# A change to a kernel

A Trainium2 kernel in raw Bass. Each change is traced through the code before it is run; then its result is given, and at the end why.

## The inputs

From the reference program:

~~~python
kernel_name = 'mk_gnn_resnorm_d4_gnn_r8_5d72dd'
~~~

The reference program's inputs, by name, type and shape:

~~~text
x: float32 [6250, 128]
src: int32 [106250]
dst: int32 [106250]
edge_attr_32: float32 [106250, 32]
edge_type_8: int32 [106250]
L0_gnn_coeffs_t: float32 [3]
L0_gnn_lin_weight: float32 [3, 128, 128]
L0_gnn_lin_bias: float32 [3, 128]
L0_gnn_att_src: float32 [3, 1, 4, 32]
L0_gnn_att_dst: float32 [3, 1, 4, 32]
L1_gnn_W1: float32 [160, 256]
L1_gnn_b1: float32 [256]
L1_gnn_g1: float32 [256]
L1_gnn_be1: float32 [256]
L1_gnn_W2: float32 [256, 128]
L1_gnn_b2: float32 [128]
L1_gnn_Wu: float32 [256, 128]
L1_gnn_bu: float32 [128]
L1_gnn_gu: float32 [128]
L1_gnn_beu: float32 [128]
L2_gnn_W: float32 [8, 128, 128]
L2_gnn_bias_term: float32 [8, 128]
L2_gnn_gate_weight: float32 [8, 128, 1]
L2_gnn_gate_bias: float32 [8, 1]
L2_gnn_loop_weight: float32 [128, 128]
L3_gnn_W: float32 [128, 128]
L3_gnn_att_src: float32 [1, 4, 32]
L3_gnn_att_dst: float32 [1, 4, 32]
L3_gnn_bias: float32 [128]
L3_gnn_gamma: float32 [128]
L3_gnn_beta: float32 [128]
~~~

## The kernel

This version passes the check below. Parts that the changes do not touch are left out, as marked.

~~~python
import concourse.bass as bass
from concourse import mybir
import numpy as np
from collections import namedtuple
from contextlib import ExitStack, contextmanager
F32 = mybir.dt.float32
I32 = mybir.dt.int32
ALU = mybir.AluOpType
ACT = mybir.ActivationFunctionType
AX = mybir.AxisListType
MAX_OVER_PARTITIONS = bass.bass_isa.ReduceOp.max
P = 128
F = 128
H = 4
C = F // H
HID = 2 * F
ED = 32
R = 8
T = 8
STACK = P // 32
GE = T * P
HOT_ON_ACT = 3
RING = 8
HALF = 4
ONE, AS = F, F + 1
TAB = AS + 2 * H
SUMS = AS + H
# ... lines 28 to 33 left out
Step = namedtuple("Step", "n slot visit group col base")
def shapes_of(n, e):
# ... lines 36 to 39 left out
    ng = -(-e // (GE * HALF)) * HALF
    return Shapes(n, e, nt, nt * P, nt * P + P, ng, nb, nbatch, nb * P)
def wait(eng, sem, value):
    if isinstance(value, int) and value <= 0:
        return
    eng.wait_ge(sem, value)
# ... lines 46 to 63 left out
def short(st):
    return st.slot % HALF, st.visit * (RING // HALF) + st.slot // HALF
# ... lines 66 to 83 left out
class Net:
    def __init__(self, nc, ctx, sh, ins, out):
        self.nc, self.ctx, self.sh, self.ins, self.out = nc, ctx, sh, ins, out
        self.phases = 0
        def sb(name, shape, dt=F32):
            return ctx.enter_context(nc.sbuf_tensor(name, shape, dt))
# ... lines 90 to 100 left out
        self.iota_row = sb("iota_row", [P, P])
        self.iota_col = sb("iota_col", [P, 1])
# ... lines 103 to 114 left out
        self.mlp_table = dram("mlp_table", (sh.NP, HID))
# ... lines 116 to 118 left out
def phase(net, names, rings=()):
# ... lines 120 to 128 left out
    with ExitStack() as ctx:
        def sb(name, shape, dt=F32):
            return ctx.enter_context(nc.sbuf_tensor(name + tag, shape, dt))
        def ps(name, shape):
            return ctx.enter_context(nc.psum_tensor(name + tag, shape, F32))
        scope = namedtuple("Scope", ["sb", "ps", "block"] + list(sems))
        with nc.Block() as block:
            yield scope(sb, ps, block, **sems)
    nc.clear_and_free_semaphores(handles)
    nc.all_engine_barrier()
def tiled(ap, n, width):
    return ap.unsqueeze(2).broadcast_to([P, n, width])
def over_tiles(ap, n, width):
    return ap.unsqueeze(1).broadcast_to([P, n, width])
# ... lines 143 to 147 left out
def norm_factors(nc, s, n, scale, shift, six, work):
# ... lines 149 to 154 left out
    dve.tensor_tensor(square, apart, apart, ALU.mult)
    dve.drain()
    dve.scalar_tensor_tensor(var, square, F / 4.0, var, ALU.mult, ALU.add)
    dve.drain()
    dve.tensor_scalar(var, var, 1.0 / F, EPS, ALU.mult, ALU.add)
# ... lines 160 to 163 left out
    dve.tensor_tensor(square, scale, scale, ALU.mult)
    dve.drain()
    dve.scalar_tensor_tensor(square, square, -0.5, var, ALU.mult, ALU.mult)
    dve.drain()
    dve.scalar_tensor_tensor(scale, square, 1.5, scale, ALU.add, ALU.mult)
    dve.drain()
    dve.scalar_tensor_tensor(shift, mean2, -0.5, scale, ALU.mult, ALU.mult)
# ... lines 171 to 181 left out
def normalise_on_dve(nc, sh, out, buf, scale, shift, i):
    for t in range(sh.NB):
        tile = i * sh.NB + t
        last = nc.vector.tensor_scalar(one_tile(out, tile), one_tile(buf, tile), scale[:, bass.ds(tile, 1)],
                                       shift[:, bass.ds(tile, 1)], ALU.mult, ALU.add)
    return last
def prepare(net):
# ... lines 189 to 192 left out
    with phase(net, names) as s:
# ... lines 194 to 215 left out
        pt = s.ps("pt", [P, 2, P])
        pf = s.ps("pf", [P, 512])
        pr = s.ps("pr", [P, 512])
        pb = s.ps("pb", [P, 512])
        LOADS = 19
        @s.block.sync
        def _(sp):
            loads = [
# ... lines 224 to 228 left out
                (att3[:, 0:1], a["L3_gnn_att_src"].rearrange("q h c -> (q h c)").unsqueeze(1)),
                (att3[:, 1:2], a["L3_gnn_att_dst"].rearrange("q h c -> (q h c)").unsqueeze(1)),
                (heads[:, :], a["heads"]),
                (bcols[:, :], a["L0_gnn_lin_bias"].rearrange("b o -> o b")),
                (brow3[:, :, :], a["L0_gnn_lin_bias"].unsqueeze(0)),
                (net.ident[:, :], a["ident"]),
                (net.iota_row[:, :], a["iota"].partition_broadcast(P)),
                (net.iota_col[:, :], a["iota"].unsqueeze(1)),
# ... lines 237 to 239 left out
                (net.base_i[:, :], a["dst_first"].unsqueeze(0)),
                (slow_i[:, :], a["window_starts"].partition_broadcast(P)),
                (net.ones_row[:, :], a["ones"].unsqueeze(0)),
# ... lines 243 to 253 left out
        def _(dve):
            dve.wait_ge(s.loaded, 16 * LOADS)
            def mixed(out, parts):
                nc.vector.tensor_scalar(out, parts[0], mix[0:out.shape[0], 0:1], None, ALU.mult)
                for b in (1, 2):
                    dve.drain()
                    nc.vector.scalar_tensor_tensor(out, parts[b], mix[0:out.shape[0], b:b + 1], out, ALU.mult, ALU.add)
# ... lines 261 to 273 left out
            for l in range(2):
                for k in range(2):
                    nc.vector.tensor_scalar(fold[:, l, k * H:k * H + H], heads[:, :], acol[:, l, k:k + 1], None, ALU.mult)
# ... lines 277 to 283 left out
            for l in range(2):
                nc.vector.tensor_copy(net.gat_w[l][:, AS:AS + 2 * H], pf[:, 16 * l:16 * l + 2 * H])
            nc.vector.tensor_copy(row[:, 0, AS:AS + 2 * H], pf[0:1, 64:64 + 2 * H])
            nc.vector.memset(row[:, :, ONE:ONE + 1], 1.0)
            nc.vector.scalar_tensor_tensor(net.rel_i[:, :, :].rearrange("p g t -> p (g t)"), src_i[:, :, :].rearrange("p g t -> p (g t)"),
                                           float(R), typ_i[:, :, :].rearrange("p g t -> p (g t)"), ALU.mult, ALU.add)
# ... lines 290 to 297 left out
            nc.vector.tensor_tensor(rel[:, :, :], dst_i[:, :, :], tiled(net.fast_base[:, :], sh.NG, T), ALU.subtract)
# ... lines 299 to 304 left out
            nc.vector.tensor_scalar(worst[:, 1:2], worst[:, 1:2], -1.0, None, ALU.mult)
# ... lines 306 to 346 left out
def gat_tables(net, layer, keep_self):
# ... lines 348 to 350 left out
    with phase(net, names) as s:
# ... lines 352 to 359 left out
        px = [s.ps(f"px{k}", [P, 8, P]) for k in range(2)]
        ph = s.ps("ph", [P, 8, 2 * P])
# ... lines 362 to 372 left out
        def _(pe):
            def multiply(i, k):
                pe.wait_ge(s.xt_ready, i + 1)
                for q, half in enumerate(halves(sh)):
                    wait(pe, s.evacuated, 2 * i - 1 + q)
                    for t in range(half.start, half.stop):
# ... lines 379 to 383 left out
        def _(dve):
            nc.vector.memset(zeros[:, :], 0.0)
            dve.drain().then_inc(s.zero_done, 1)
            def evacuate(i, k):
# ... lines 388 to 390 left out
                for q, half in enumerate(halves(sh)):
                    dve.wait_ge(s.half_product, 2 * i + q + 1)
                    nc.vector.tensor_tensor(tab[:, k, half, :], ph[:, half, 0:TAB], over_tiles(net.gat_row[:, layer, :], half.stop - half.start, TAB), ALU.add).then_inc(s.evacuated, 1)
                dve.drain().then_inc(s.tab_done, 1)
                nc.vector.tensor_copy(net.att[:, bass.ds(i * sh.NB, sh.NB), :], tab[:, k, :, AS:TAB])
# ... lines 396 to 400 left out
            nc.vector.tensor_scalar(most[:, H:2 * H], most[:, H:2 * H], -1.0, None, ALU.mult)
# ... lines 402 to 404 left out
            nc.vector.tensor_tensor(work[:, :, :], net.att[:, :, H:2 * H], over_tiles(most_all[:, 0:H], sh.NT, H), ALU.add)
# ... lines 406 to 410 left out
            nc.vector.scalar_tensor_tensor(net.adc[:, :, H:2 * H], work[:, :, :], SLOPE, work[:, :, :], ALU.mult, ALU.max)
# ... lines 412 to 433 left out
def segment_max(net, keep_self):
# ... lines 435 to 437 left out
    with phase(net, names) as s:
        idx = s.sb("idx", [P, T], I32)
        drow = s.sb("drow", [P, GE], I32)
        rows = s.sb("rows", [P, T, TAB])
        away = s.sb("away", [P, GE])
        cand = s.sb("cand", [P, GE])
# ... lines 444 to 446 left out
        iota_base = s.sb("iota_base", [P, 1])
        p_as = s.ps("p_as", [P, GE])
# ... lines 449 to 453 left out
        def _(sp):
            def body():
                with sp.Fori(0, sh.NG) as g:
# ... lines 457 to 459 left out
                    sp.dma_start(drow[:, :], a["dst_rows"][bass.ds(g, 1), :].rearrange("g e -> (g e)").partition_broadcast(P)).then_inc(s.loaded, 16)
# ... lines 461 to 465 left out
        def _(pool):
            def body():
                with pool.Fori(0, sh.NG) as g:
                    pool.wait_ge(s.loaded, (g + 1) * 32)
                    pool.sem_inc(s.pool_passed, 1)
                    for t in range(T):
                        pool.indirect_dma_start(
                            out=rows[:, t, :], out_offset=None, in_=net.gat_table[:, :],
                            in_offset=bass.IndirectOffsetOnAxis(ap=idx[:, t:t + 1], axis=0),
                        ).then_inc(s.gathered, 16)
            where_wide(pool, body)
        @s.block.tensor
        def _(pe):
            def body():
                with pe.Fori(0, sh.NG) as g:
                    pe.wait_ge(s.gathered, (g + 1) * 16 * T)
                    for h in range(H):
                        wait(pe, s.head_done, g * H + h)
                        for t in range(T):
                            last = nc.tensor.matmul(p_as[:, t * P:(t + 1) * P], rows[:, t, AS + h:AS + h + 1].broadcast_to([P, P]),
                                                    net.ident[:, :], start=True, stop=True)
                        last.then_inc(s.spread_over, 1)
            where_wide(pe, body)
        @s.block.vector
        def _(dve):
            def body():
                nc.vector.memset(most[:, :, :], -BIG)
                dve.drain()
                with dve.Fori(0, sh.NG) as g:
                    dve.wait_ge(s.loaded, (g + 1) * 32)
                    for h in range(H):
                        dve.wait_ge(s.spread_over, g * H + h + 1)
                        dve.sem_inc(s.dve_passed, 1)
                        with dve.Fori(0, sh.NT) as k:
                            nc.vector.tensor_tensor(iota_base[:, :], net.iota_col[:, :], net.slow_base[:, bass.ds(k, 1)], ALU.add)
                            dve.drain()
                            nc.vector.tensor_scalar(away[:, :], drow[:, :], iota_base[:, 0:1], -BIG, ALU.not_equal, ALU.mult)
                            dve.drain()
                            nc.vector.tensor_tensor(cand[:, :], away[:, :], p_as[:, :], ALU.add)
                            dve.drain()
                            nc.vector.tensor_reduce(best[:, :], cand[:, :], AX.X, ALU.max)
                            dve.drain()
                            nc.vector.tensor_tensor(most[:, bass.ds(k, 1), h], most[:, bass.ds(k, 1), h], best[:, :], ALU.max)
                            dve.drain()
                        dve.drain().then_inc(s.head_done, 1)
                if keep_self:
                    nc.vector.tensor_tensor(most[:, :, :], most[:, :, :], net.att[:, :, 0:H], ALU.max)
                    dve.drain()
                nc.vector.tensor_scalar(most[:, :, :], most[:, :, :], -BIG / 4, None, ALU.max)
                dve.drain()
                nc.vector.tensor_tensor(work[:, :, :], most[:, :, :], net.adc[:, :, 0:H], ALU.add)
                dve.drain()
                nc.vector.scalar_tensor_tensor(net.adc[:, :, H:2 * H], work[:, :, :], SLOPE, work[:, :, :], ALU.mult, ALU.max)
                dve.drain().then_inc(s.c_done, 1)
            where_wide(dve, body)
def pick(eng, net, program):
    if net.only is not None:
        program(net.only)
        return
    fits = eng.value_load(net.fits[0:1, 0:1], min_val=0, max_val=1)
    with eng.If(fits == 1):
        program(True)
    with eng.Else():
        program(False)
def window(eng, net, st, fast):
    if not fast:
        return st.base
    return eng.value_load(net.base_i[0:1, bass.ds(st.group, 1)], min_val=0, max_val=net.sh.NP - 1)
def base_column(net, st, fast):
    table = net.fast_base if fast else net.slow_base
    return table[:, bass.ds(st.col, 1)]
def edge_pass(net, kind):
    nc, sh, a = net.nc, net.sh, net.ins
    gat, mlp, rel = (kind == k for k in ("gat", "mlp", "rel"))
    names = ["always", "weights_in", "onehot", "turned_onehot", "adc_gathered", "logits", "weights_ready",
             "messages", "summed", "sums_copied", "sums_turned", "added", "edge_product", "pre",
             "scaled", "hidden", "index_in", "w1e_zero", "deviation", "onehot_rest", "pool_passed", "sp_passed"]
    width = TAB if gat else HID if mlp else F
    rings = ["operands_in", "gathered"]
    with phase(net, names, rings) as s:
        idx = s.sb("idx", [P, T], I32)
        dsts = s.sb("dsts", [P, T], I32)
        rows = s.sb("rows", [P, RING, T, width])
        reld = s.sb("reld", [P, T])
        hot = s.sb("hot", [P, HALF, T, P])
        if gat:
# ... lines 552 to 564 stand in the diff
            w1em = s.sb("w1em", [P, 1])
            gamma = s.sb("gamma", [P, HID])
            beta = s.sb("beta", [P, HID])
            junk = s.sb("junk", [P, T, HID])
            stats = s.sb("stats", [P, RING, 2, T])
            eps = s.sb("eps", [P, 1])
# ... lines 571 to 578 stand in the diff
        def depth(fast, k):
            return k if fast else 1
        @s.block.sync
        def _(sp):
            def load(st, fast):
                half, _ = short(st)
                if gat:
                    wait(sp, s.turned_onehot, st.n - depth(fast, HALF) + 1)
                    wait(sp, s.adc_gathered, st.n - depth(fast, HALF) + 1)
                if mlp:
                    wait(sp, s.edge_product, 2 * (st.n - depth(fast, HALF) + 1))
                if not fast:
                    wait(sp, s.onehot, st.n)
                    wait(sp, s.summed, st.n)
                    wait(sp, s.gathered[0], st.n * 16 * T)
                    sp.sem_inc(s.sp_passed, 1)
                    sp.dma_start(idx[:, :], indices[:, bass.ds(st.group, 1), :].rearrange("p g t -> p (g t)")).then_inc(s.index_in, 16)
                    sp.dma_start(dsts[:, :], a["dst_cols"][bass.ds(st.group, 1), :, :].rearrange("g p t -> p (g t)")).then_inc(s.operands_in[half], 16)
                if gat:
                    first = window(sp, net, st, fast)
                    sp.dma_start(drow[:, half, :], a["dst_rows"][bass.ds(st.group, 1), :].rearrange("g e -> (g e)").partition_broadcast(P)).then_inc(s.operands_in[half], 16)
                    sp.dma_start(adw[:, half, :], net.adc_table[bass.ds(first, P), :]).then_inc(s.operands_in[half], 16)
                if mlp:
                    sp.dma_start(eat[:, half, :, :], a["edge_t"][bass.ds(st.group, 1), :, :, :].rearrange("g k h e -> k (g h) e")).then_inc(s.operands_in[half], 16)
            if mlp:
                sp.wait_ge(s.w1e_zero, 1)
                for j in range(STACK):
                    sp.dma_start(w1e[j * ED:(j + 1) * ED, j, :], a["L1_gnn_W1"][F:F + ED, :]).then_inc(s.weights_in, 16)
                sp.dma_start(gamma[:, :], a["L1_gnn_g1"].partition_broadcast(P)).then_inc(s.weights_in, 16)
                sp.dma_start(beta[:, :], a["L1_gnn_be1"].partition_broadcast(P)).then_inc(s.weights_in, 16)
            pick(sp, net, lambda fast: drive(sp, sh, [(lambda st: load(st, fast), [0])], fast))
        def operands(fast):
            return (32 if gat else 16 if mlp else 0) + (0 if fast else 16)
        def wait_operands(eng, st, fast):
            half, visit = short(st)
            wait(eng, s.operands_in[half], (visit + 1) * operands(fast))
        @s.block.gpsimd
        def _(pool):
            def gather(st, fast):
                if not fast:
                    pool.wait_ge(s.index_in, (st.n + 1) * 16)
                wait(pool, s.summed, st.n - depth(fast, RING) + 1)
                pool.sem_inc(s.pool_passed, 1)
                of = net.rel_i if rel else net.src_i
                for t in range(T):
                    pool.indirect_dma_start(
                        out=rows[:, st.slot, t, :], out_offset=None, in_=table[:, :],
                        in_offset=bass.IndirectOffsetOnAxis(ap=of[:, st.group, t:t + 1] if fast else idx[:, t:t + 1], axis=0),
                    ).then_inc(s.gathered[st.slot], 16)
            pick(pool, net, lambda fast: drive(pool, sh, [(lambda st: gather(st, fast), [0])], fast))
        @s.block.vector
        def _(dve):
            def one_hot(st, fast):
                k, half = st.slot % 2, st.slot % HALF
                wait_operands(dve, st, fast)
                wait(dve, s.summed, st.n - depth(fast, HALF) + 1)
                if fast:
                    away = net.reld[:, st.group, 0:by_dve]
                else:
# ... lines 638 to 649 stand in the diff
                dve.wait_ge(s.gathered[st.slot], (st.visit + 1) * 16 * T)
                wait(dve, s.weights_ready, st.n - depth(fast, 2) + 1)
                zk = z[:, k, :].rearrange("p (t h) -> p t h", h=H)
                z2k = z2[:, k, :].rearrange("p (t h) -> p t h", h=H)
                nc.vector.tensor_tensor(zk, rows[:, st.slot, :, AS:AS + H], p_adc[k][:, :, 0:H], ALU.add)
                dve.drain()
                nc.vector.scalar_tensor_tensor(z2[:, k, :], z[:, k, :], SLOPE, z[:, k, :], ALU.mult, ALU.max)
                dve.drain()
                nc.vector.tensor_tensor(zk, z2k, p_adc[k][:, :, H:2 * H], ALU.subtract)
                dve.drain()
                nc.vector.tensor_scalar(z[:, k, :], z[:, k, :], 0.0, None, ALU.min).then_inc(s.logits, 1)
# ... lines 661 to 667 stand in the diff
                for half in range(2):
                    dve.wait_ge(s.edge_product, 2 * st.n + half + 1)
                    tt = slice(half * T // 2, (half + 1) * T // 2)
                    nc.vector.tensor_tensor(rows[:, st.slot, tt, :], rows[:, st.slot, tt, :], p_pre[half][:, :, :], ALU.add).then_inc(s.pre, 1)
            def scale(st, fast):
                dve.wait_ge(s.deviation, st.n + 1)
# ... lines 674 to 682 stand in the diff
                if gat:
                    dve.wait_ge(s.sums_turned, st.n + 1)
                    part, dpart = net.acc[:, 0, bass.ds(first, P)], net.den[:, bass.ds(first, P)]
                    nc.vector.tensor_tensor(part, part, p_turn[k][:, 0:P], ALU.add)
                    nc.vector.tensor_tensor(dpart, dpart, p_turn[k][0:1 + H, P:2 * P], ALU.add)
                elif mlp:
                    dve.wait_ge(s.summed, st.n + 1)
                    part = net.acc[:, :, bass.ds(first, P)]
                    nc.vector.tensor_tensor(part, part, p_sum[k][:, :, :], ALU.add)
                else:
                    dve.wait_ge(s.summed, st.n + 1)
                    part = net.acc[:, 0, bass.ds(first, P)]
                    nc.vector.tensor_tensor(part, part, p_sum[k][:, 0:P], ALU.add)
                dve.drain().then_inc(s.added, 1)
            if mlp:
                nc.vector.memset(eps[:, :], EPS)
                nc.vector.tensor_scalar(minus_iota[:, :], net.iota_row[:, :], -1.0, None, ALU.mult)
# ... lines 700 to 705 stand in the diff
                    nc.vector.tensor_reduce(mean, block, AX.X, ALU.add)
                    dve.drain()
                    nc.vector.tensor_scalar(mean, mean, -1.0 / HID, None, ALU.mult)
# ... lines 709 to 714 stand in the diff
                    return lambda *steps: stage(*steps, fast)
                if gat:
                    stages = [(of(logits), [1]), (of(one_hot), [0]), (of(weigh), [1]), (of(add), [2])]
                    if not fast:
                        stages = [(of(one_hot), [0]), (of(logits), [0]), (of(weigh), [0]), (of(add), [0])]
                elif mlp:
                    stages = [(of(one_hot), [0]), (of(pre), [0]), (of(add), [3]), (of(scale), [1])]
                    if not fast:
                        stages = [(of(one_hot), [0]), (of(pre), [0]), (of(scale), [0]), (of(add), [0])]
                else:
                    stages = [(of(one_hot), [0]), (of(add), [1])]
                drive(dve, sh, stages, fast)
            pick(dve, net, program)
        @s.block.scalar
        def _(act):
# ... lines 730 to 736 stand in the diff
                wait(act, s.sums_turned, st.n - depth(fast, 2) + 1)
                nc.scalar.copy(sums[:, k, :], p_sum[k][:, 0:SUMS]).then_inc(s.sums_copied, 1)
            def square(st, fast):
                k = st.slot % 2
                wait(act, s.scaled, st.n - depth(fast, RING) + 1)
                for t in range(T):
                    if t % (T // 2) == 0:
                        act.wait_ge(s.pre, 2 * st.n + t // (T // 2) + 1)
                    nc.scalar.activation(junk[:, t, :], rows[:, st.slot, t, :], ACT.Square, accum_out=stats[:, st.slot, 0, t:t + 1])
                act.drain()
                nc.scalar.activation(stats[:, st.slot, 0, :], stats[:, st.slot, 0, :], ACT.Sqrt, scale=1.0 / HID, bias=eps[:, 0:1]).then_inc(s.deviation, 1)
            def one_hot(st, fast):
                act.wait_ge(s.onehot, st.n + 1)
                half = st.slot % HALF
                for t in range(by_dve, T):
                    nc.scalar.activation(hot[:, half, t, :], minus_iota[:, :], ACT.Abs, bias=net.reld[:, st.group, t:t + 1] if fast else reld[:, t:t + 1])
                act.drain()
                rest = hot[:, half, by_dve:T, :]
                nc.scalar.activation(rest, rest, ACT.Relu, scale=-1.0, bias=1.0).then_inc(s.onehot_rest, 1)
            def gelu(st, fast):
                k = st.slot % 2
                act.wait_ge(s.scaled, st.n + 1)
                nc.scalar.activation(rows[:, st.slot, :, :], rows[:, st.slot, :, :], ACT.Gelu).then_inc(s.hidden, 1)
            def program(fast):
                def of(stage):
                    return lambda *steps: stage(*steps, fast)
                if gat:
                    stages = [(of(weights), [1]), (of(copy_sums), [1])]
                else:
                    stages = [(of(one_hot), [0]), (of(square), [0]), (of(gelu), [1 if fast else 0])]
                drive(act, sh, stages, fast)
            if not rel:
                pick(act, net, program)
        @s.block.tensor
        def _(pe):
            def spread_adc(st, fast):
                k, half = st.slot % 2, st.slot % HALF
                pe.wait_ge(s.turned_onehot, st.n + 1)
                wait_operands(pe, st, fast)
                wait(pe, s.logits, st.n - depth(fast, 2) + 1)
                for t in range(T):
                    last = nc.tensor.matmul(p_adc[k][:, t, 0:2 * H], hot_t[:, k, t * P:(t + 1) * P], adw[:, half, :], start=True, stop=True)
                last.then_inc(s.adc_gathered, 1)
            def edges(st, fast):
                ring = st.slot % HALF
                wait_operands(pe, st, fast)
                for half in range(2):
                    wait(pe, s.pre, 2 * st.n - 1 + half if fast else 2 * st.n)
                    for j in range(T // 2):
                        last = nc.tensor.matmul(p_pre[half][:, j, :], eat[:, ring, half, :], w1e[:, j, :], start=True, stop=True)
                    last.then_inc(s.edge_product, 1)
            def add_up(st, fast):
                k, half = st.slot % 2, st.slot % HALF
                if gat:
                    pe.wait_ge(s.messages, st.n + 1)
                    wait(pe, s.sums_copied, st.n - depth(fast, 2) + 1)
                    for t in range(T):
                        last = nc.tensor.matmul(p_sum[k][:, 0:SUMS], hot[:, half, t, :], rows[:, st.slot, t, 0:SUMS], start=(t == 0), stop=(t == T - 1))
                elif mlp:
                    pe.wait_ge(s.hidden, st.n + 1)
                    pe.wait_ge(s.onehot_rest, st.n + 1)
                    wait(pe, s.added, st.n - depth(fast, 2) + 1)
                    for b in range(2):
                        for t in range(T):
                            last = nc.tensor.matmul(p_sum[k][:, b, :], rows[:, st.slot, t, b * F:(b + 1) * F], hot[:, half, t, :], start=(t == 0), stop=(t == T - 1))
                else:
                    pe.wait_ge(s.onehot, st.n + 1)
                    pe.wait_ge(s.gathered[st.slot], (st.visit + 1) * 16 * T)
                    wait(pe, s.added, st.n - depth(fast, 2) + 1)
                    for t in range(T):
                        last = nc.tensor.matmul(p_sum[k][:, 0:P], rows[:, st.slot, t, :], hot[:, half, t, :], start=(t == 0), stop=(t == T - 1))
                last.then_inc(s.summed, 1)
            def turn(st, fast):
                k = st.slot % 2
                pe.wait_ge(s.sums_copied, st.n + 1)
                wait(pe, s.added, st.n - depth(fast, 2) + 1)
                nc.tensor.transpose(p_turn[k][:, 0:P], sums[:, k, 0:F], net.ident[:, :])
                nc.tensor.transpose(p_turn[k][0:1 + H, P:2 * P], sums[:, k, ONE:SUMS], net.ident[:, :]).then_inc(s.sums_turned, 1)
            def program(fast):
                def of(stage):
                    return lambda *steps: stage(*steps, fast)
                if gat:
# ... lines 819 to 828 left out
def gat_finish(net, last):
# ... lines 830 to 832 left out
    with phase(net, names) as s:
# ... lines 834 to 846 left out
        pa = [s.ps(f"pa{k}", [P, 8, P]) for k in range(2)]
        pd = [s.ps(f"pd{k}", [P, 8, 64]) for k in range(2)]
# ... lines 849 to 852 left out
        def _(sp):
            if not last:
                return
            for k, name in enumerate(("bias", "gamma", "beta")):
# ... lines 857 to 870 left out
        def _(pool):
# ... lines 872 to 874 left out
            with pool.Fori(0, sh.NBATCH) as i:
                own = net.h_self[:, bass.ds(i * nb, nb), :].rearrange("p t (h c) -> p t h c", c=C)
                nc.gpsimd.tensor_tensor(own, own, e[:, bass.ds(i * nb, nb), :].unsqueeze(3).broadcast_to([P, nb, H, C]), ALU.mult).then_inc(s.self_done, 1)
        @s.block.scalar
        def _(act):
            if last:
                act.wait_ge(s.self_logits, 1)
                nc.scalar.activation(e[:, :, :], e[:, :, :], ACT.Exp).then_inc(s.self_weights, 1)
# ... lines 883 to 908 left out
        def _(dve):
            def by_head(ap):
                return ap.rearrange("p t (h c) -> p t h c", c=C)
            def per_head(ap):
                return ap.unsqueeze(3).broadcast_to([P, nb, H, C])
            if last:
                nc.vector.tensor_tensor(loop_logit[:, :, :], net.att[:, :, 0:H], net.adc[:, :, 0:H], ALU.add)
                dve.drain()
                nc.vector.scalar_tensor_tensor(e[:, :, :], loop_logit[:, :, :], SLOPE, loop_logit[:, :, :], ALU.mult, ALU.max)
# ... lines 918 to 922 left out
            def divide(i, k):
# ... lines 924 to 938 left out
                nc.vector.tensor_tensor(by_head(o[:, tiles, :]), by_head(sums), per_head(share[:, :, :]), ALU.mult)
                dve.drain().then_inc(s.used, 1)
                if last:
                    nc.vector.tensor_tensor(o[:, tiles, :], o[:, tiles, :], over_tiles(vec[:, 0, :], nb, F), ALU.add)
# ... lines 943 to 950 left out
            if last:
                norm_factors(nc, s, 1, scale[:, :], shift[:, :], six, work)
                with dve.Fori(0, sh.NBATCH) as i:
                    tiles = bass.ds(i * nb, nb)
                    dve.wait_ge(s.inner_normed, i + 1)
                    nc.vector.tensor_tensor(o[:, tiles, :], o[:, tiles, :], over_tiles(vec[:, 1, :], nb, F), ALU.mult)
                    dve.drain()
                    nc.vector.tensor_tensor(o[:, tiles, :], o[:, tiles, :], over_tiles(vec[:, 2, :], nb, F), ALU.add)
# ... lines 959 to 968 left out
def mlp_tables(net):
# ... lines 970 to 972 left out
    with phase(net, names) as s:
        w = s.sb("w1x", [P, HID])
        b = s.sb("b1", [P, HID])
# ... lines 976 to 978 left out
        tab = s.sb("tab", [P, 2, sh.NB, HID])
        px = [s.ps(f"px{k}", [P, 8, P]) for k in range(2)]
        ph = s.ps("ph", [P, 8, HID])
# ... lines 982 to 993 left out
        def _(pe):
            def multiply(i, k):
                pe.wait_ge(s.xt_ready, i + 1)
                for q, half in enumerate(halves(sh)):
                    wait(pe, s.evacuated, 2 * i - 1 + q)
                    for t in range(half.start, half.stop):
# ... lines 1000 to 1005 left out
        def _(dve):
            def evacuate(i, k):
                wait(dve, stored[k], uses_before(i, k) * 16)
                for q, half in enumerate(halves(sh)):
                    dve.wait_ge(s.half_product, 2 * i + q + 1)
                    nc.vector.tensor_tensor(tab[:, k, half, :], ph[:, half, :], over_tiles(b[:, :], half.stop - half.start, HID), ALU.add).then_inc(s.evacuated, 1)
# ... lines 1012 to 1015 left out
            nc.vector.tensor_scalar(m[:, :], m[:, :], -1.0 / HID, None, ALU.mult)
# ... lines 1017 to 1032 left out
def mlp_finish(net):
    nc, sh, a = net.nc, net.sh, net.ins
    names = ["w_in", "w2_turned", "w2_copied", "w2u", "w2u_ready", "pool_passed", "x_staged", "x_turned", "sums_staged", "xt_ready", "product", "read",
             "variance", "rooted", "normed", "scaled", "activated", "factors", "act_passed"]
    with phase(net, names) as s:
# ... lines 1038 to 1051 left out
        px = [s.ps(f"px{k}", [P, 8, P]) for k in range(2)]
        pu = [s.ps(f"pu{k}", [P, 8, P]) for k in range(2)]
# ... lines 1054 to 1057 left out
        def _(sp):
            for to, of in [(w2[:, :, :], a["L1_gnn_W2"].rearrange("(k p) o -> p k o", p=P)),
                           (b2[:, :], a["L1_gnn_b2"].unsqueeze(1)),
# ... lines 1061 to 1069 left out
        def _(act):
# ... lines 1071 to 1078 left out
            def gelu(i, k):
                act.wait_ge(s.scaled, i + 1)
# ... lines 1081 to 1089 left out
        def _(pe):
# ... lines 1091 to 1106 left out
            nc.tensor.matmul(pu[1][:, 2, :], b2[:, 0:1].broadcast_to([P, P]), wu[:, 1, :], start=True, stop=True).then_inc(s.w2u, 1)
# ... lines 1108 to 1110 left out
        def _(dve):
            def join(i, k):
                tiles = bass.ds(i * nb, nb)
                dve.wait_ge(s.product, i + 1)
                nc.vector.tensor_tensor(o[:, tiles, :], pu[k][:, 0:nb, :], over_tiles(vec[:, 2, :], nb, F), ALU.add)
                dve.drain().then_inc(s.read, 1)
                for t in range(nb):
                    tile = one_tile(o, i * nb + t)
                    nc.vector.scalar_tensor_tensor(tile, w2u[:, 2, :], net.degree[:, bass.ds(i * nb + t, 1)], tile, ALU.mult, ALU.add)
                dve.drain()
                moments(nc, sh, six, o, i)
            def affine(i, k):
                tiles = bass.ds(i * nb, nb)
                dve.wait_ge(s.normed, i + 1)
                nc.vector.tensor_tensor(o[:, tiles, :], o[:, tiles, :], over_tiles(vec[:, 0, :], nb, F), ALU.mult)
                dve.drain()
                nc.vector.tensor_tensor(o[:, tiles, :], o[:, tiles, :], over_tiles(vec[:, 1, :], nb, F), ALU.add)
                dve.drain().then_inc(s.scaled, 1)
            def residual(i, k):
                tiles = bass.ds(i * nb, nb)
                dve.wait_ge(s.activated, i + 1)
                nc.vector.scalar_tensor_tensor(net.x[:, tiles, :], net.x[:, tiles, :], 2.0, o[:, tiles, :], ALU.mult, ALU.add)
# ... lines 1133 to 1149 left out
def rel_tables(net):
# ... lines 1151 to 1154 left out
    with phase(net, names) as s:
# ... lines 1156 to 1168 left out
        px = s.ps("px", [P, 8, P])
        ph = [s.ps(f"ph{k}", [P, R, F]) for k in range(2)]
        pg = [s.ps(f"pg{k}", [P, sh.NB, 64]) for k in range(2)]
        stored = [s.stored0, s.stored1]
        table = net.rel_table.rearrange("(t p r) f -> t p (r f)", p=P, r=R)
        by_dve = 4
# ... lines 1175 to 1185 left out
        def _(act):
# ... lines 1187 to 1190 left out
            def gates(i, k):
# ... lines 1192 to 1195 left out
                for t in range(sh.NB):
                    act.wait_ge(s.read, i * sh.NB + t + 1)
                    for r in range(by_dve, R):
# ... lines 1199 to 1228 left out
        def _(dve):
            def fill(i, k):
                dve.wait_ge(s.gate_product, i + 1)
                wait(dve, s.gate_ready, i - 1)
                nc.vector.tensor_tensor(logit[:, k, :, :], pg[k][:, :, 0:R], over_tiles(bg_all[:, :], sh.NB, R), ALU.add).then_inc(s.gate_logits, 1)
                wait(dve, stored[k], uses_before(i, k) * sh.NB * 16)
                for t in range(sh.NB):
# ... lines 1236 to 1240 left out
                    nc.vector.tensor_tensor(tab[:, k, t, 0:by_dve, :], tab[:, k, t, 0:by_dve, :], tiled(gate[:, k, t, 0:by_dve], by_dve, F), ALU.mult).then_inc(s.dve_scaled, 1)
            dve.wait_ge(s.w_in, 64)
            nc.vector.tensor_tensor(work[:, :, :], w[:, :, :], gw[:, :, :], ALU.mult)
# ... lines 1244 to 1246 left out
            nc.vector.tensor_tensor(work[0:1, :, :], b[0:1, :, :], gw[0:1, :, :], ALU.mult)
# ... lines 1248 to 1257 left out
        def _(sp):
# ... lines 1259 to 1265 left out
            for to, of in [(w[:, :, :], a["L2_gnn_W"].rearrange("r i o -> i r o")),
                           (b[:, :, :], a["L2_gnn_bias_term"].rearrange("r o -> (r o)").partition_broadcast(P).rearrange("p (r o) -> p r o", r=R)),
                           (gw[:, :, :], a["L2_gnn_gate_weight"].rearrange("r o q -> (r o q)").partition_broadcast(P).rearrange("p (r o) -> p r o", r=R)),
                           (gb[:, :], a["L2_gnn_gate_bias"].rearrange("r q -> (r q)").unsqueeze(0))]:
# ... lines 1270 to 1273 left out
def rel_finish(net):
    nc, sh, a = net.nc, net.sh, net.ins
    names = ["w_in", "pool_passed", "x_staged", "x_turned", "sums_staged", "xt_ready", "product", "read", "variance", "rooted", "factors"]
    with phase(net, names) as s:
# ... lines 1278 to 1285 left out
        px = [s.ps(f"px{k}", [P, 8, P]) for k in range(2)]
        pu = [s.ps(f"pu{k}", [P, 8, P]) for k in range(2)]
# ... lines 1288 to 1331 left out
def build(nc, sh, ins, out, only=None):
    with ExitStack() as ctx:
        net = Net(nc, ctx, sh, ins, out)
        net.only = only
        prepare(net)
        gat_tables(net, 0, keep_self=False)
        segment_max(net, keep_self=False)
        edge_pass(net, "gat")
        gat_finish(net, last=False)
# ... lines 1341 to 1346 left out
        net.h_self = ctx.enter_context(nc.sbuf_tensor("h_self", [P, sh.NT, F], F32))
        gat_tables(net, 1, keep_self=True)
        segment_max(net, keep_self=True)
        edge_pass(net, "gat")
        gat_finish(net, last=True)
# ... lines 1352 to 1356 left out
def layout(sh, inputs):
# ... lines 1358 to 1362 left out
    ep = sh.NG * GE
# ... lines 1364 to 1371 left out
    arrays["dst_rows"] = dst.reshape(sh.NG, GE)
    arrays["dst_first"] = np.ascontiguousarray(dst[::GE])
# ... lines 1374 to 1379 left out
    arrays["heads"] = np.kron(np.eye(H), np.ones((C, 1))).astype(np.float32)
    return arrays
def program(nc, inputs, only=None):
# ... lines 1383 to 1397 left out
~~~

## The check

Each version is built for the chip and then run in the instruction-level simulator with its race detector on. The run must end, and the outputs must be finite and agree with the reference within bounds. A version can fail by a data race, a semaphore race, a deadlock, NaN or inf, wrong values, a read of memory that it has not written, or a refusal by the build. The simulator fills memory that was never written with NaN and refuses most reads of bytes that still belong to an earlier tile.

## Change 1, to the kernel above

~~~diff
--- before.py
+++ after.py
@@ -552,13 +552,15 @@
             drow = s.sb("drow", [P, HALF, GE], I32)
             adw = s.sb("adw", [P, HALF, 2 * H])
             hot_t = s.sb("hot_t", [P, 2, GE])
-            iota_base = s.sb("iota_base", [P, 2])
             z = s.sb("z", [P, 2, T * H])
             z2 = s.sb("z2", [P, 2, T * H])
             sums = s.sb("sums", [P, 2, SUMS])
             p_adc = [s.ps(f"p_adc{k}", [P, T, 64]) for k in range(2)]
             p_sum = [s.ps(f"p_sum{k}", [P, 512]) for k in range(2)]
             p_turn = [s.ps(f"p_turn{k}", [P, 512]) for k in range(2)]
+            p_keep = s.ps("p_keep", [P, 512])
+            p_weight = s.ps("p_weight", [P, 2, T, H])
+            p_base = p_keep[:, 2 * P:2 * P + 2]
         if mlp:
             eat = s.sb("eat", [P, HALF, T // STACK, P])
             w1e = s.sb("w1e", [P, STACK, HID])
@@ -571,8 +573,12 @@
             minus_iota = s.sb("minus_iota", [P, P])
             p_pre = [s.ps(f"p_pre{k}", [P, T // 2, HID]) for k in range(2)]
             p_sum = [s.ps(f"p_sum{k}", [P, 2, P]) for k in range(2)]
+            p_affine = s.ps("p_affine", [P, 2, HID])
         if rel:
             p_sum = [s.ps(f"p_sum{k}", [P, 512]) for k in range(2)]
+        if not gat:
+            p_keep = s.ps("p_keep", [P, 512])
+        p_iota = p_keep[:, 0:P]
         table = net.gat_table if gat else net.mlp_table if mlp else net.rel_table
         indices = net.rel_index if rel else a["src_cols"].rearrange("g p t -> p g t")
         by_dve = T - HOT_ON_ACT if mlp else T
@@ -638,12 +644,12 @@
                     nc.vector.tensor_scalar(reld[:, :], dsts[:, :], base_column(net, st, fast), None, ALU.subtract)
                     dve.drain()
                     away = reld[:, 0:by_dve]
-                nc.vector.tensor_tensor(hot[:, half, 0:by_dve, :], tiled(away, by_dve, P), over_tiles(net.iota_row[:, :], by_dve, P), ALU.is_equal).then_inc(s.onehot, 1)
+                nc.vector.tensor_tensor(hot[:, half, 0:by_dve, :], tiled(away, by_dve, P), over_tiles(p_iota[:, :], by_dve, P), ALU.is_equal).then_inc(s.onehot, 1)
                 if gat:
                     wait(dve, s.adc_gathered, st.n - depth(fast, 2) + 1)
-                    nc.vector.tensor_tensor(iota_base[:, k:k + 1], net.iota_col[:, :], base_column(net, st, fast), ALU.add)
+                    nc.vector.tensor_tensor(p_base[:, k:k + 1], net.iota_col[:, :], base_column(net, st, fast), ALU.add)
                     dve.drain()
-                    nc.vector.tensor_scalar(hot_t[:, k, :], drow[:, half, :], iota_base[:, k:k + 1], None, ALU.is_equal).then_inc(s.turned_onehot, 1)
+                    nc.vector.tensor_tensor(hot_t[:, k, :], drow[:, half, :], p_base[:, k:k + 1].broadcast_to([P, GE]), ALU.is_equal).then_inc(s.turned_onehot, 1)
             def logits(st, fast):
                 k = st.slot % 2
                 dve.wait_ge(s.adc_gathered, st.n + 1)
@@ -661,7 +667,7 @@
             def weigh(st, fast):
                 dve.wait_ge(s.weights_ready, st.n + 1)
                 hr = rows[:, st.slot, :, 0:F].rearrange("p t (h c) -> p t h c", c=C)
-                wt = rows[:, st.slot, :, AS:AS + H].unsqueeze(3).broadcast_to([P, T, H, C])
+                wt = p_weight[:, st.slot % 2, :, :].unsqueeze(3).broadcast_to([P, T, H, C])
                 nc.vector.tensor_tensor(hr, hr, wt, ALU.mult).then_inc(s.messages, 1)
             def pre(st, fast):
                 dve.wait_ge(s.gathered[st.slot], (st.visit + 1) * 16 * T)
@@ -674,9 +680,9 @@
                 nc.vector.reciprocal(stats[:, st.slot, 1, :], stats[:, st.slot, 0, :])
                 dve.drain()
                 for t in range(T):
-                    nc.vector.scalar_tensor_tensor(rows[:, st.slot, t, :], rows[:, st.slot, t, :], stats[:, st.slot, 1, t:t + 1], gamma[:, :], ALU.mult, ALU.mult)
-                dve.drain()
-                nc.vector.tensor_tensor(rows[:, st.slot, :, :], rows[:, st.slot, :, :], over_tiles(beta[:, :], T, HID), ALU.add).then_inc(s.scaled, 1)
+                    nc.vector.scalar_tensor_tensor(rows[:, st.slot, t, :], rows[:, st.slot, t, :], stats[:, st.slot, 1, t:t + 1], p_affine[:, 0, :], ALU.mult, ALU.mult)
+                dve.drain()
+                nc.vector.tensor_tensor(rows[:, st.slot, :, :], rows[:, st.slot, :, :], over_tiles(p_affine[:, 1, :], T, HID), ALU.add).then_inc(s.scaled, 1)
             def add(st, fast):
                 k = st.slot % 2
                 first = window(dve, net, st, fast)
@@ -700,6 +706,8 @@
                 nc.vector.memset(w1e[:, :, :], 0.0)
                 dve.drain().then_inc(s.w1e_zero, 1)
                 dve.wait_ge(s.weights_in, 16 * (STACK + 2))
+                nc.vector.tensor_copy(p_affine[:, 0, :], gamma[:, :])
+                nc.vector.tensor_copy(p_affine[:, 1, :], beta[:, :])
                 for j in range(STACK):
                     block = w1e[j * ED:(j + 1) * ED, j, :]
                     mean = w1em[j * ED:(j + 1) * ED, :]
@@ -709,6 +717,7 @@
                     dve.drain()
                     nc.vector.tensor_scalar(block, block, mean, None, ALU.add)
                     dve.drain()
+            nc.vector.tensor_copy(p_iota[:, :], net.iota_row[:, :])
             dve.drain().then_inc(s.always, 1)
             def program(fast):
                 def of(stage):
@@ -730,7 +739,10 @@
             def weights(st, fast):
                 k = st.slot % 2
                 act.wait_ge(s.logits, st.n + 1)
-                nc.scalar.activation(rows[:, st.slot, :, AS:AS + H], z[:, k, :].rearrange("p (t h) -> p t h", h=H), ACT.Exp).then_inc(s.weights_ready, 1)
+                wait(act, s.messages, st.n - depth(fast, 2) + 1)
+                zk = z[:, k, :].rearrange("p (t h) -> p t h", h=H)
+                nc.scalar.activation(rows[:, st.slot, :, AS:AS + H], zk, ACT.Exp)
+                nc.scalar.activation(p_weight[:, k, :, :], zk, ACT.Exp).then_inc(s.weights_ready, 1)
             def copy_sums(st, fast):
                 k = st.slot % 2
                 act.wait_ge(s.summed, st.n + 1)
~~~

### Trace

1. Hunks in order.
- Hunk 1 (gat): SBUF `iota_base` goes; PSUM `p_keep` [P, 512] and `p_weight` [P, 2, T, H] come; `p_base` is columns 256:258 of `p_keep`.
- Hunk 2: `p_affine` [P, 2, HID] for mlp; `p_keep` for mlp and rel; `p_iota = p_keep[:, 0:P]` for all kinds.
- Hunk 3 (DVE `one_hot`): reads `p_iota`; writes `p_base`; the `hot_t` compare becomes a `tensor_tensor` with a broadcast operand.
- Hunk 4 (DVE `weigh`): `wt` comes from `p_weight[:, st.slot % 2]`.
- Hunk 5 (DVE `scale`): gamma and beta are read from `p_affine`.
- Hunk 6: two copies fill `p_affine`. Hunk 7: one copy fills `p_iota`.
- Hunk 8 (ACT `weights`): a new wait on `messages`, and two Exp activations, into `rows` and into `p_weight`.

2. PSUM space, with 8 banks of 2 KiB per partition.
- gat: `p_adc` is 8 x 64 x 4 = 2048 B, twice; `p_sum` and `p_turn` are 2048 B, twice each; `p_keep` is 2048 B; `p_weight` is 2 x 8 x 4 x 4 = 256 B. That is seven full banks and part of the eighth, and it fits even if `p_weight` is padded to a bank.
- mlp: `p_pre` is 4 x 256 x 4 = 4096 B, twice, so banks 0 to 3; `p_sum` is 1024 B, twice, so one bank packed or two padded; `p_affine` 2048 B; `p_keep` 2048 B. That is 7 or 8 banks. In either layout `p_affine` and `p_keep` start on a bank boundary.
- rel: three banks.

SBUF shrinks by 8 bytes per partition. Space closes.

3. Is any name left dangling? `iota_base` was used in edge_pass only in the two lines of hunk 3, and both now use `p_base`. `segment_max` has its own. `p_iota` is defined after all three branches, and each kind has `p_keep` by then: gat from hunk 1, the others from `if not gat:`.

4. Operand rules. Every new PSUM write is fp32, by DVE or ACT. The Trainium skill's PSUM page warns that a VectorE instruction may take only one tensor input from PSUM, the second being read as zeros.
- `one_hot`: `away` is SBUF, `p_iota` is PSUM.
- `hot_t`: `drow` is SBUF, `p_base` is PSUM.
- `weigh`: `hr` is SBUF, `wt` is PSUM.
- `scale`: `rows` with `p_affine[:, 0, :]` (the scalar `stats` is SBUF), then `rows` with `p_affine[:, 1, :]`.

One PSUM input each. GpSimd and DMA touch none of the new buffers.

5. Does the int32 `drow` against an fp32 `p_base` in `tensor_tensor` alter the values? VectorE computes in fp32 and converts integer inputs, exactly below 2^24, and the row numbers are compared as before. `prepare` already subtracts a tiled base table from `dst_i` with the same instruction. Shapes: `p_base[:, k:k+1].broadcast_to([P, GE])` is [128, 1024], matching `drow[:, half, :]` and `hot_t[:, k, :]`.

6. Are `p_iota` and `p_affine` written before they are read? `nc.vector.tensor_copy(p_iota[:, :], net.iota_row[:, :])` sits outside `if mlp`, so all three kinds run it, and `dve.drain().then_inc(s.always, 1)` follows directly, ahead of `pick(dve, net, program)`. Only DVE reads it. The gamma and beta copies follow `dve.wait_ge(s.weights_in, 16 * (STACK + 2))`, that is 96 for four `w1e` loads plus gamma and beta, so both sources have landed; drains stand before `program`. `p_affine` is DVE-only too, so no second engine meets its bank.

7. `p_keep` in gat holds `p_iota` and `p_base` in one bank. Could another engine collide there? Its users are the set-up copy, the `one_hot` compare, the base add and the `hot_t` compare, all on DVE. The base add is followed by `dve.drain()` before the `hot_t` compare. Two steps later, `p_base[:, k]` is rewritten after `wait(dve, s.adc_gathered, st.n - depth(fast, 2) + 1)`, which PE meets only after `pe.wait_ge(s.turned_onehot, st.n + 1)`; that semaphore is raised by the old `hot_t` compare. The old reader has therefore finished.

8. `p_weight` has both halves in one bank, with ACT writing and DVE reading. Can ACT write half k for step n while DVE reads the other half for step n-1? The new wait alone does not prevent that: fast, it asks `messages` >= n-1, which is only weigh(0) to weigh(n-2). `drive` is left out; its list gives logits lag 1, one_hot lag 0, weigh lag 1, add lag 2. Read as tick offsets:
- Tick 1: logits(0), one_hot(1), weigh(0).
- Tick 2: logits(1), one_hot(2), weigh(1), add(0).
- Tick 5: logits(4), one_hot(5), weigh(4), add(3).

ACT for n=1 passes `act.wait_ge(s.logits, st.n + 1)` at 2. That increment is on the last instruction of logits(1), behind three drains, and weigh(0) stands before them on DVE. So weigh(0) is finished. For n=4, logits(4) follows weigh(3) in the same way; the last step has the same order. In the other direction, weigh(n) waits `weights_ready` >= n+1, raised by the PSUM activation itself. Writer and reader alternate strictly, and the bank suspicion closes on the `s.logits` wait together with the drains inside `logits`.

9. Slow path: DVE does one_hot, logits, weigh, add per step. ACT for step n needs `logits` n+1 and `messages` n; weigh(n-1) precedes logits(n). Same order, no collision.

10. Can the new wait deadlock? For n=0 and n=1 fast the values are -1 and 0. A static one is skipped by `wait`; a loop expression has the same form as `wait(act, s.sums_turned, st.n - depth(fast, 2) + 1)` on this engine. For n=6 it needs 5, raised by weigh(4), which precedes logits(5) and logits(6) on DVE. weigh(4) needs weights(4), earlier on ACT. The chain runs backwards only. `messages` is raised by DVE alone, so no semaphore race arises.

11. The `rows` Exp lost its increment; does `weights_ready` still cover it? The skill's TensorE page calls ACT strict FIFO, and its PSUM page says an attached update fires on completion. The PSUM Exp starts behind the `rows` Exp, and the reader of `rows[..., AS:AS+H]` is PE's `add_up`, which additionally waits `messages` n+1, after weigh(n). Neither activation reads the other's output, so no drain is needed between them. Both read `z[:, k, :]`; logits(n+2) rewrites it after `weights_ready` >= n+1, raised by the second. A checker that wanted an explicit drain here is the one residual doubt.

12. Values: `p_weight[:, k]` is [P, 8, 4], as is `zk`; the broadcast to [P, T, H, C] matches `hr`. Both Exps take the same input, so numerator and denominator agree.

13. Weighing. No fault was followed to a failure. The riskiest new access is ACT's write of `p_weight` in the bank DVE reads for the previous step; `act.wait_ge(s.logits, st.n + 1)` closes it, because logits(n) is drained behind weigh(n-1). Next is the undrained pair of activations, covered by ACT's FIFO order. The forecast is that the version passes.

Verdict before the run: it passes the check (chance of passing: 83 in 100).

### Result

The version passed the check. It also gave the right result on a Trainium2 chip.

## Why change 1 passed

A near version failed with a data race:

~~~text
PsumBankConflict: PSUM bank conflict (core 0): Activation WRITE(p_keep_4) and the earlier DVE WRITE(p_keep_4) both use PSUM bank 6, partitions 0-31, and nothing orders them: the earlier instruction is DVE instruction #83 and engine Activation is only synchronized with DVE instructions through #81.
Prior Instruction I-5540 : DVE TensorTensor out=[dt.float32@p_keep_4_set+257:[[512, 128], [1, 1]]] in=[dt.float32@iota_col_set:[[1, 128], [1, 1]], dt.float32@fast_base_set+1:[[104, 128], [1, 1]]] op=AluOpType.add 
[cut]
~~~

From that version to this one:

~~~diff
--- before.py
+++ after.py
@@ -560,5 +560,5 @@
             p_turn = [s.ps(f"p_turn{k}", [P, 512]) for k in range(2)]
             p_keep = s.ps("p_keep", [P, 512])
-            p_weight = p_keep[:, P:P + 2 * T * H].rearrange("p (k t h) -> p k t h", k=2, h=H)
+            p_weight = s.ps("p_weight", [P, 2, T, H])
             p_base = p_keep[:, 2 * P:2 * P + 2]
         if mlp:
~~~

The change gives ACT a new PSUM write, `nc.scalar.activation(p_weight[:, k, :, :], zk, ACT.Exp)`, while DVE keeps both `p_iota` and `p_base` in `p_keep`. What keeps them apart is `p_weight = s.ps("p_weight", [P, 2, T, H])`, a tensor outside the `p_keep` bank.

The near version placed `p_weight` at columns 128:192 of `p_keep`, with `p_base` at 256:258. The columns are disjoint, but the bank is shared. The message names an ACT write of `p_keep_4` and DVE #83, which writes `p_keep_4_set+257`: the `p_base` add with k = 1. ACT was ordered with DVE only through #81. #81 is likely the last instruction of `logits`, which raises `s.logits`; the listed DVE stages put `one_hot` right after `logits`, so its base add was free to meet the Exp.

In the passing version DVE alone touches `p_keep`. Inside the `p_weight` bank, `weigh` of the previous step stands on DVE before `logits`, whose drains precede the increment ACT waits for; `weigh` itself waits for `weights_ready`.

The rule is the PSUM page's: two engines need ordering per bank and quadrant, whatever the columns. The message applies the same rule.

The trace in hindsight. The forecast was right. Steps 7 and 8 decided it: step 7 finds every user of `p_keep` on DVE, and step 8 orders ACT and DVE inside the separate `p_weight` bank. Step 8 read the stage lags while `drive` is left out, so its tick table was an inference; the near version's message, where ACT is synchronized through #81 and not #83, agrees with it. The pass settles for the checker the doubt in step 11 about two Exps with no drain between them, and the chip run gave the right result too. The trace did not say that sharing `p_keep` would have failed, but its grounds cover that case.

To carry over. When a change moves small operands into PSUM, list for each bank every engine that reads or writes it; disjoint columns do not separate two engines, so a write signalled from one stage needs its own bank or quadrant, or an order against the next stage's accesses.
